# A change to a kernel

A Trainium2 kernel in Tile. Each change is traced through the code before it is run; then its result is given, and at the end why.

## The inputs

From the reference program:

~~~python
kernel_name = 'mk_decoder_postln_d1_seqx_r4_bd1d26'
~~~

The reference program's inputs, by name, type and shape:

~~~text
x: float32 [16, 256, 256]
ctx_1024: float32 [16, 256, 256]
L0_attn_wq: float32 [256, 256]
L0_attn_bq: float32 [256]
L0_attn_wk: float32 [256, 256]
L0_attn_bk: float32 [256]
L0_attn_wv: float32 [256, 256]
L0_attn_bv: float32 [256]
L0_attn_wo: float32 [256, 256]
L0_attn_bo: float32 [256]
L0_attn_w1: float32 [16, 256]
L0_attn_b1: float32 [256]
L0_attn_w2: float32 [256, 16]
L0_attn_b2: float32 [16]
L0_attn_hadamard: float32 [8, 8]
L0_attn_rot: float32 [16, 8, 3]
L0_xattn_wq1: float32 [16, 16, 16]
L0_xattn_wk1: float32 [16, 16, 16]
L0_xattn_wq2: float32 [16, 16, 16]
L0_xattn_wk2: float32 [16, 16, 16]
L0_xattn_wv: float32 [16, 16, 16]
L0_xattn_wo: float32 [256, 256]
L0_xattn_gain: float32 []
L0_ffn_router_w: float32 [256, 4]
L0_ffn_router_b: float32 [4]
L0_ffn_load_balancer: float32 [4]
L0_ffn_sw_w1: float32 [256, 1024]
L0_ffn_sw_w3: float32 [256, 1024]
L0_ffn_sw_w2: float32 [1024, 256]
L0_ffn_me_eq_w: float32 [256, 256]
L0_ffn_me_eq_b: float32 [256]
L0_ffn_me_wv: float32 [256, 256]
L0_ffn_me_bv: float32 [256]
L0_ffn_me_wo: float32 [256, 256]
L0_ffn_me_bo: float32 [256]
L0_ffn_me_c1w: float32 [256, 512]
L0_ffn_me_c1b: float32 [512]
L0_ffn_me_c2w: float32 [512, 256]
L0_ffn_me_c2b: float32 [256]
L0_ffn_ce_syn_w: float32 [256, 256]
L0_ffn_ce_syn_b: float32 [256]
L0_ffn_ce_wv: float32 [256, 256]
L0_ffn_ce_bv: float32 [256]
L0_ffn_ce_wo: float32 [256, 256]
L0_ffn_ce_bo: float32 [256]
L0_ffn_ce_n1g: float32 [256]
L0_ffn_ce_n1b: float32 [256]
L0_ffn_ce_f1w: float32 [256, 512]
L0_ffn_ce_f1b: float32 [512]
L0_ffn_ce_f2w: float32 [512, 256]
L0_ffn_ce_f2b: float32 [256]
L0_ffn_ce_n2g: float32 [256]
L0_ffn_ce_n2b: float32 [256]
L0_ffn_ce_gen_w: float32 [256, 256]
L0_ffn_ce_gen_b: float32 [256]
L0_ffn_ml_w1: float32 [256, 1024]
L0_ffn_ml_b1: float32 [1024]
L0_ffn_ml_w2: float32 [1024, 256]
L0_ffn_ml_b2: float32 [256]
~~~

## The kernel

This version passes the check below. Parts that the changes do not touch are left out, as marked.

~~~python
import math
from contextlib import ExitStack
import concourse.bass as bass
import concourse.tile as tile
from concourse import mybir
from concourse.masks import make_identity
from concourse._compat import with_exitstack
F32 = mybir.dt.float32
I32 = mybir.dt.int32
AF = mybir.ActivationFunctionType
ALU = mybir.AluOpType
AX = mybir.AxisListType
P = 128
B, S, D = 16, 256, 256
H, HD, NQ = 16, 16, 8
NT = B * S
NCH = NT // P
NPAIR = B // 2
TB = 2 * S
CPB = TB // P
FF = 1024
EPS = 1e-5
PSUM = bass.MemoryType.PSUM
ORDERED = {mybir.EngineType.PE, mybir.EngineType.Activation, mybir.EngineType.DVE}
class Plan:
    def __init__(self):
        self.due, self.jobs, self.now = {}, [], 0
    def at(self, t, fn, *args):
        self.due.setdefault(t, []).append((fn, args))
    def later(self, d, fn, *args):
        self.at(self.now + d, fn, *args)
    def job(self, first, last, fn, *args):
        self.at(first, self.jobs.append, (last, first, fn, args))
    def run(self, t):
        self.now = t
        while self.due.get(t):
            for fn, args in self.due.pop(t):
                fn(*args)
# ... lines 39 to 46 left out
def bc(ap, axis, n):
    shape = list(ap.shape)
    return ap.unsqueeze(axis).to_broadcast(shape[:axis] + [n] + shape[axis:])
@with_exitstack
def decoder_kernel(ctx: ExitStack, tc: tile.TileContext, a: dict, out: bass.AP):
    nc = tc.nc
    PE, DVE, ACT, POOL, SP = nc.tensor, nc.vector, nc.scalar, nc.gpsimd, nc.sync
# ... lines 54 to 57 left out
    tiny = ctx.enter_context(tc.tile_pool(name="tiny", bufs=3))
# ... lines 59 to 62 left out
        SP.dma_start(out=xs[:, q * CPB:(q + 1) * CPB, :], in_=x_v[:, q * CPB:(q + 1) * CPB, :])
    load_x(0)
    def mat(pool, key, n, eng=SP):
        k = a[key].shape[0]
        t = pool.tile([P, k // P, n], F32, tag=key, name=key)
        eng.dma_start(out=t, in_=a[key].rearrange("(c p) f -> p c f", p=P))
        return t
    def col(pool, key, eng=SP):
# ... lines 71 to 74 left out
    def row(pool, key, eng=SP):
# ... lines 76 to 79 left out
    def row_bc(pool, key, eng=SP):
# ... lines 81 to 84 left out
    def mm(out_, lhsT, rhs, start=True, stop=True):
        PE.matmul(out=out_, lhsT=lhsT, rhs=rhs, start=start, stop=stop)
# ... lines 87 to 91 left out
        for _ in range(3):
# ... lines 93 to 97 left out
    def layernorm(pool, src, dst):
# ... lines 99 to 105 left out
        DVE.tensor_scalar(ve, mv[:, :, 1], EPS, None, ALU.add)
        r = rsqrt(pool, ve, CPB)
        for c in range(CPB):
            DVE.tensor_scalar(
                dst[:, c, :], src[:, c, :], mv[:, c, 0:1], r[:, c:c + 1], ALU.subtract, ALU.mult
            )
    def norm(n):
# ... lines 113 to 117 left out
        POOL.tensor_scalar(ve, mv[:, 1:2], EPS, None, ALU.add)
        r = rsqrt(tiny, ve, 1, POOL)
        POOL.tensor_scalar(xs[:, n, :], xs[:, n, :], mv[:, 0:1], r, ALU.subtract, ALU.mult)
    def transposed(ps, sb, src, tag, eng):
        t = sb.tile([P, 2, TB], F32, tag=tag, name=tag)
        for c in range(2):
            pt = ps.tile([P, 512], F32, tag="sm", name="pt")
            for n in range(CPB):
                PE.transpose(pt[:, n * P:(n + 1) * P], src[:, n, c * P:(c + 1) * P], ident)
            if (eng + c) % 2:
                ACT.copy(t[:, c, :], pt)
# ... lines 129 to 131 left out
    wF = ctx.enter_context(tc.tile_pool(name="wF", bufs=1))
    fw = {}
    def ffn_small():
        for key, n in (("ce_f1w", 2 * D), ("ce_gen_w", D)):
            fw[key] = mat(wF, f"L0_ffn_{key}", n)
        for key in ("ce_f1b", "me_c1b", "ml_b1"):
            fw[key] = col(wF, f"L0_ffn_{key}", POOL)
        for key in ("ce_n1g", "me_c2b", "ce_gen_b", "ml_b2"):
            fw[key] = row_bc(wF, f"L0_ffn_{key}", POOL)
        xw = wF.tile([P, 2, D + 4], F32, tag="xw", name="xw")
        POOL.dma_start(out=xw[:, :, D:], in_=a["L0_ffn_router_w"].rearrange("(c p) f -> p c f", p=P))
# ... lines 143 to 149 stand in the diff
        mw = wF.tile([P, 2, 2 * D], F32, tag="mw", name="mw")
        mb = wF.tile([P, 4], F32, tag="mb", name="mb")
        rb = row_bc(wF, "L0_ffn_ce_f2b", POOL)
        return xw, xb, tri, mw, mb, rb
    def ffn_products(wH, w2, ps):
        fw["me_c1w"] = mat(wH, "L0_ffn_me_c1w", 2 * D)
# ... lines 156 to 162 stand in the diff
        cbo = row_bc(wH, "L0_ffn_ce_bo", POOL)
        n1b = row_bc(wH, "L0_ffn_ce_n1b", POOL)
        def turned(w):
            t = w2.tile([P, 2, D], F32, tag="turned", name="turned", bufs=1)
            pt = ps.tile([P, 512], F32, tag="sm", name="pt")
            for c in range(2):
                for k in range(2):
                    PE.transpose(
                        pt[:, (2 * c + k) * P:(2 * c + k + 1) * P], w[:, k, c * P:(c + 1) * P], ident
                    )
            DVE.tensor_copy(t.rearrange("p c n -> p (c n)"), pt)
            return t
        def product(w, v, n, o):
            wt = turned(w)
            yield
            for m in range(2):
                pp = ps.tile([P, 512], F32, tag="sm", name="pp")
                for c in range(2):
                    mm(pp[:, :n], wt[:, c, m * P:(m + 1) * P], v[:, c, :], c == 0, c == 1)
                DVE.tensor_copy(o[:, m, :n], pp[:, :n])
                yield
        yield
        m1 = wH.tile([P, 2, 2 * D], F32, tag="m1", name="m1")
        yield from product(fw["me_wo"], fw["me_c1w"], 2 * D, m1)
        yield
        turn("me_eq_w")
        m2 = wH.tile([P, 2, 2 * D], F32, tag="m2", name="m2")
        yield from product(fw["me_wv"], m1, 2 * D, m2)
        yield
        yield from product(fw["me_eq_w"], m2, 2 * D, mw)
        terms = [(w, v, c) for w, v in ((m2, "me_eq_b|"), (m1, "me_bv|"), (fw["me_c1w"], "me_bo|")) for c in range(2)]
        for f in range(4):
            pb = ps.tile([P, 512], F32, tag="sm", name="pb")
            for i, (w, v, c) in enumerate(terms):
                mm(pb[:, :1], w[:, c, f * P:(f + 1) * P], fw[v][:, c:c + 1], i == 0, i == len(terms) - 1)
            DVE.tensor_tensor(mb[:, f:f + 1], pb[:, :1], fw["me_c1b"][:, f:f + 1], ALU.add)
# ... lines 199 to 202 left out
        c1 = wH.tile([P, 2, 2 * D], F32, tag="m1", name="c1")[:, :, :D]
        yield from product(fw["ce_wv"], fw["ce_wo"], D, c1)
        for c in range(2):
            o = c1[:, c, c * P:(c + 1) * P]
            DVE.tensor_tensor(o, o, ident, ALU.add)
# ... lines 208 to 213 left out
        pb = ps.tile([P, 512], F32, tag="sm", name="pb")
        def rows_of(v):
            t = w2.tile([P, 2, D], F32, tag="turned", name="rowsof", bufs=1)[:, :, :P]
            DVE.tensor_copy(t, bc(fw[v], 2, P))
            return t
        for i, (v, w) in enumerate((("ce_syn_b|", c1), ("ce_bv|", ce_wo))):
            v = rows_of(v)
            for c in range(2):
                mm(pb[:, :D], v[:, c, :], w[:, c, :], (i, c) == (0, 0), (i, c) == (1, 1))
        DVE.tensor_tensor(xb[:, :D], pb[:, :D], cbo, ALU.add)
        yield
        pb = ps.tile([P, 512], F32, tag="sm", name="pb")
        for f in range(4):
            for c in range(2):
                mm(pb[:, f:f + 1], fw["ce_f1w"][:, c, f * P:(f + 1) * P], fw["ce_n1b|"][:, c:c + 1], c == 0, c == 1)
        DVE.tensor_tensor(fw["ce_f1b"], fw["ce_f1b"], pb[:, :4], ALU.add)
        pb = ps.tile([P, 512], F32, tag="sm", name="pb")
        v = rows_of("ce_n2b|")
        for c in range(2):
            mm(pb[:, :D], v[:, c, :], fw["ce_gen_w"][:, c, :], c == 0, c == 1)
        DVE.tensor_tensor(fw["ce_gen_b"], fw["ce_gen_b"], pb[:, :D], ALU.add)
        for w, g in (("ce_f1w", "ce_n1g|"), ("ce_gen_w", "ce_n2g|")):
            for c in range(2):
                DVE.tensor_scalar(fw[w][:, c, :], fw[w][:, c, :], fw[g][:, c:c + 1], None, ALU.mult)
        DVE.tensor_tensor(rb, rb, n1b, ALU.add)
    cmp_ = ExitStack()
    cm = cmp_.enter_context(tc.tile_pool(name="cm", bufs=1))
    vaug2 = []
    for k in range(2):
        v = cm.tile([P, CPB, H, 32], F32, tag=f"vaug{k}", name=f"vaug{k}")
        vaug2.append(v)
    tails, heads, folds = (ExitStack() for _ in range(3))
    right = ctx.enter_context(ExitStack())
    tl = tails.enter_context(tc.tile_pool(name="tl", bufs=1))
    dr = tails.enter_context(tc.tile_pool(name="drA", bufs=2, space=bass.MemoryType.DRAM))
    hd = heads.enter_context(tc.tile_pool(name="hd", bufs=1))
    ps = heads.enter_context(tc.tile_pool(name="psA", bufs=1, space=PSUM))
    pse = heads.enter_context(tc.tile_pool(name="psAe", bufs=1, space=PSUM))
    psb = heads.enter_context(tc.tile_pool(name="psAb", bufs=3, space=PSUM))
    wH = folds.enter_context(tc.tile_pool(name="wH", bufs=1, side="right"))
    w2 = folds.enter_context(tc.tile_pool(name="w2", bufs=1, side="right"))
    banks = [ps]
    LAST = 16 * NPAIR
    def first_attention():
        plan = Plan()
        wk = mat(hd, "L0_attn_wk", D)
        w1p = hd.tile([P, 2, D], F32, tag="w1p", name="w1p")
# ... lines 261 to 267 stand in the diff
        bq = col(hd, "L0_attn_bq", ACT)
        for q in range(1, NPAIR):
            load_x(q)
        bv, bo = (row_bc(hd, f"L0_attn_{n}", POOL) for n in ("bv", "bo"))
        xTs, qTs, sums16, ratios, rqTs, rqbs, zs, ovs, os_, ots, encs, pes = ({} for _ in range(12))
        def bank(name):
            return banks[0].tile([P, 512], F32, tag="sm", name=name)
        def turn_x(q, c):
            xq = xs[:, q * CPB:(q + 1) * CPB, :]
            xT = xTs[q, c] = hd.tile([P, TB], F32, tag="xT", name="xT", bufs=4)
            pt = bank("ptx")
            for n in range(CPB):
                PE.transpose(pt[:, n * P:(n + 1) * P], xq[:, n, c * P:(c + 1) * P], ident)
            DVE.tensor_copy(xT, pt)
            if c == 1:
                POOL.tensor_tensor(xq, xq, bc(bo, 1, CPB), ALU.add)
        def project(q, side, cc):
            w, bias = ((wk, bk), (wq, bq))[side]
            qT = qTs[q, side, cc] = hd.tile([P, TB], F32, tag="qT", name=f"qT{q}{side}", bufs=2)
            pq = bank("pq")
            for c in range(2):
                mm(pq, w[:, c, cc * P:(cc + 1) * P], xTs[q, c], c == 0, c == 1)
            DVE.tensor_scalar(qT, pq, bias[:, cc:cc + 1], None, ALU.add)
        def values(q, half):
            pv = bank("pv")
            for i in range(2):
                n = 2 * half + i
                for c in range(2):
                    mm(pv[:, i * D:(i + 1) * D], xTs[q, c][:, n * P:(n + 1) * P], wv[:, c, :], c == 0, c == 1)
            DVE.tensor_tensor(
                vaug2[q % 2][:, 2 * half:2 * half + 2, :, 0:16], pv.rearrange("p (n h d) -> p n h d", n=2, h=H),
                bc(bv.rearrange("p (h d) -> p h d", h=H), 1, 2), ALU.add,
            )
        def hidden(t):
            q, i = divmod(t, 16)
            side, cc, par, fc = i // 8, i // 4 % 2, i // 2 % 2, i % 2
            phs = [psb.tile([P, 2, 512], F32, tag="big", name="ph") for _ in range(2)]
            for g in (0, 2, 1, 3):
                r = slice(32 * g, 32 * g + 32)
                mm(phs[g // 2][:, g % 2, :], w1p[r, par, fc * P:(fc + 1) * P], qTs[q, side, cc][r, :])
            hs = []
            for gp in range(2):
                h = hd.tile([P, 2, 512], F32, tag="h", name="h", bufs=4)
                ACT.activation(h, phs[gp], AF.Tanh, bias=b1[:, fc:fc + 1])
                hs.append(h)
            return hs
        def outer(t, hs):
            q, i = divmod(t, 16)
            side, cc, u = i // 8, i // 4 % 2, i % 4
            par, fc = u // 2, u % 2
# ... lines 318 to 336 left out
        def rotate(q, side, ee):
# ... lines 338 to 340 left out
            for b in range(2):
                for cc in range(2):
                    mm(
                        pr[64 * cc:64 * cc + 64, b * S:(b + 1) * S], mix[:, cc, q, 1, :],
                        ee[cc][:, (1 - b) * S:(2 - b) * S], False, b == 1,
                    )
            sq = tl.tile([P, 512], F32, tag="sq", name=f"sq{q}{side}", bufs=2)
            ACT.activation(sq, pr, AF.Square)
            plan.job(plan.now + 1, plan.now + 1, norms, q, side, (sq,))
        def norms(q, side, sqs):
            p16 = bank("p16")[:, :CPB * H].rearrange("p (n h) -> p n h", h=H)
            for n in range(CPB):
                for i, sq in enumerate(sqs):
                    s = b16 if len(sqs) == 1 else selc[:, i, :]
                    mm(p16[:, n, :], sq[:, n * P:(n + 1) * P], s, i == 0, i == len(sqs) - 1)
            rc = tl.tile([P, CPB, H], F32, tag="rc", name=f"rc{q}{side}", bufs=2)
            DVE.reciprocal(rc, p16)
            ra = ratios[q, side] = tl.tile([P, CPB, H], F32, tag=f"ra{side}", name=f"ra{q}{side}", bufs=2)
            DVE.tensor_tensor(ra, p16, rc, ALU.mult)
            if side == 1:
                plan.job(plan.now + 1, plan.now + 1, queries, q)
        def queries(q):
            pw = bank("ptr")
            for n in range(CPB):
                PE.transpose(pw[:H, n * P:(n + 1) * P], ratios[q, 1][:, n, :], ident)
            rqT = tl.tile([H, 512], F32, tag="rqT", name="rqT", bufs=1)
            DVE.tensor_copy(rqT, pw[:H, :])
            rqTs[q] = dr.tile([H, 512], F32, tag="rqd", name="rqd")
            SP.dma_start(out=rqTs[q], in_=rqT)
            per = 1 if q < NPAIR - 1 else 2
            t0 = 16 * q + 25 if per == 1 else plan.now + 5
            for u in range(8):
                t = t0 + 2 * u // per
                plan.at(max(t - 4, plan.now + 1), spread, q, u)
                for gp in range(2):
                    plan.at(t + gp // per, scores, q, u, gp)
                    plan.at(t + gp // per + 1, exps, q, u, gp)
                tw = t + 1 // per + 2
                plan.job(tw, tw + 2, weigh, q, u)
        def spread(q, u):
            b, k = divmod(u, 4)
            rqbs[u] = tl.tile([P, 4, S], F32, tag="rqb", name="rqb", bufs=3)
            SP.dma_start(
                out=rqbs[u], in_=rqTs[q][4 * k:4 * k + 4, b * S:(b + 1) * S].partition_broadcast(P)
            )
# ... lines 386 to 396 stand in the diff
            for jc in range(2):
                for g in range(4):
                    mm(
                        po[32 * g:32 * g + 32, :S], vaug2[q % 2][:, 2 * b + jc, 4 * k + g, :],
# ... lines 401 to 407 stand in the diff
                    plan.job(plan.now + 1, plan.now + 4 + t, finish1, q, b, t)
        def finish1(q, b, t):
            pn = bank("pn")
            for k in range(4):
                PE.transpose(pn[:, k * P:(k + 1) * P], ovs[q, b, k][:, t * P:(t + 1) * P], ident)
            pn_v = pn.rearrange("p (h d) -> p h d", h=H)
            rd = tiny.tile([P, H], F32, tag="rd", name="rd")
            DVE.reciprocal(rd, pn_v[:, :, 16])
            DVE.tensor_tensor(os_[b][:, t], pn_v[:, :, 0:16], bc(rd, 2, HD), ALU.mult)
            if t == 1:
                plan.job(plan.now + 1, plan.now + 6, finish2, q, b)
        def finish2(q, b):
            pt = bank("pto")
# ... lines 421 to 423 left out
                    PE.transpose(pt[:, (2 * t + c) * P:(2 * t + c + 1) * P], of[:, c * P:(c + 1) * P], ident)
            ot = ots[b] = cm.tile([P, 2, 2, P], F32, tag="ot", name="ot", bufs=2)
            DVE.tensor_copy(ot.rearrange("p t c i -> p (t c i)"), pt)
            plan.job(plan.now + 1, plan.now + 6, finish3, q, b)
        def finish3(q, b):
            pf = bank("pf")
            for t in range(2):
                for c in range(2):
                    mm(pf[:, t * D:(t + 1) * D], ots[b][:, t, c, :], wo[:, c, :], c == 0, c == 1)
            n0 = q * CPB + 2 * b
            xv = xs[:, n0:n0 + 2, :]
# ... lines 435 to 440 stand in the diff
        POOL.affine_select(mask8, mask8, [[16, 8]], ALU.is_ge, 0.0, base=15, channel_multiplier=-1)
        mpar = hd.tile([P, 2], F32, tag="mpar", name="mpar")
# ... lines 443 to 526 stand in the diff
                if q:
                    plan.job(s0 - 6, s0 - 4 + c, turn_x, q, c)
            for side in range(2):
                for cc in range(2):
                    f = s0 + 8 * side + 4 * cc
                    if f:
                        plan.job(f - 3, f - 1, project, q, side, cc)
            for half in range(2):
                plan.job(*((s0 + 15, s0 + 24 + half) if q < NPAIR - 1 else (LAST - 2, 0)), values, q, half)
        last = [None]
        def step(t):
            plan.now = t
            hs = None
            if t < LAST:
                hs = hidden(t)
            plan.take()
            plan.run(t)
            if last[0] is not None:
                outer(t - 1, last[0])
            last[0] = hs
            plan.take()
        return plan, step, fold
    LAG = 3
    START, OPEN, LAST2 = -8, 6, 32 * NPAIR - 19
    units = [(q, b, k) for q in range(NPAIR) for b in range(2) for k in range(4)]
    sec, kT2, qp2, late = {}, [None, None], [None, None], []
    def cross_weights(wb):
        mask8 = wb.tile([P, 8], F32, tag="mask8", name="mask8b")
        POOL.memset(mask8, 1.0)
        POOL.affine_select(mask8, mask8, [[-16, 8]], ALU.is_ge, 0.0, base=0, channel_multiplier=1)
        POOL.affine_select(mask8, mask8, [[16, 8]], ALU.is_ge, 0.0, base=15, channel_multiplier=-1)
        mask4 = wb.tile([P, 4], F32, tag="mask4", name="mask4b")
        POOL.memset(mask4, 1.0)
        POOL.affine_select(mask4, mask4, [[-32, 4]], ALU.is_ge, 0.0, base=0, channel_multiplier=1)
        POOL.affine_select(mask4, mask4, [[32, 4]], ALU.is_ge, 0.0, base=31, channel_multiplier=-1)
        gain = sec["gain"] = wb.tile([P, 1], F32, tag="gain", name="gain")
        POOL.dma_start(out=gain, in_=a["L0_xattn_gain"].partition_broadcast(P))
        sec["woT"] = mat(wb, "L0_xattn_woT", D)
        for t in range(2):
            bd = wb.tile([P, 2, 8, 32], F32, tag=f"bda{t}", name=f"bda{t}")
# ... lines 567 to 572 stand in the diff
                raws.append(raw)
# ... lines 574 to 584 stand in the diff
                pe = banks[0].tile([P, 512], F32, tag="sm", name="pex")
                mm(pe[:, :P], turned[0], turned[1])
                DVE.tensor_scalar(
                    bd[:, cc, :, 0:HD], pe[:, :P].rearrange("p (a b) -> p a b", a=8), 0.25, None, ALU.mult
                )
                yield
        wvr = wb.tile([P, 4, HD], F32, tag="wvr", name="wvr")
        POOL.memset(wvr, 0.0)
        wv_v = a["L0_xattn_wvT"].rearrange("(k g d) e -> g d k e", k=4, g=4)
        for g in range(4):
            POOL.dma_start(out=wvr[32 * g:32 * g + HD], in_=wv_v[g])
        wvm = wb.tile([P, 4], F32, tag="wvm", name="wvm")
        DVE.tensor_reduce(wvm, wvr, AX.X, ALU.add)
        DVE.tensor_scalar(wvm, wvm, 1.0 / HD, None, ALU.mult)
        DVE.tensor_tensor(wvr, wvr, bc(wvm, 2, HD), ALU.subtract)
        wvp = sec["wvp"] = wb.tile([P, 4, 4, HD], F32, tag="wvp", name="wvp")
        for k in range(4):
            DVE.tensor_tensor(wvp[:, k], bc(wvr[:, k, :], 1, 4), bc(mask4, 2, HD), ALU.mult)
    def keys_queries(pool, k):
# ... lines 604 to 624 stand in the diff
            c = cxs[q].rearrange("p n (h d) -> p n h d", d=HD)
            POOL.tensor_copy(cxp[:, :, 4 * k:4 * k + 4, 0:16], c[:, :, 4 * k:4 * k + 4, :])
        def turn_keys(q, k):
            turned_keys.add((q, k))
            pt = bank("ptk")
            for n in range(CPB):
                PE.transpose(
                    pt[:, n * P:(n + 1) * P], cxp[:, n, 4 * k:4 * k + 4, :].rearrange("p g r -> p (g r)"), ident
                )
            ACT.copy(kT2[q % 2][:, k, :], pt)
        def turn_x(q, c):
# ... lines 636 to 648 stand in the diff
            pv = bank("pvb")
            for i in range(2):
                n = 2 * half + i
# ... lines 652 to 658 stand in the diff
            )
        def quarter(j, m):
            parts = []
# ... lines 662 to 668 stand in the diff
                        p1[:, gi, t, :], qp2[q % 2][r, k, b, t, ic * P:(ic + 1) * P],
                        kT2[q % 2][r, k, b * S:(b + 1) * S],
                    )
                parts.append(one)
            if j >= LAG:
                lq, lb, lk = units[j - LAG]
                jc, lgp = m // 2, 1 - m % 2
                p2 = [bank("p2").rearrange("p (t i) -> p t i", t=2) for _ in range(2)]
                def two(t, gi):
                    r = slice(32 * (2 * lgp + gi), 32 * (2 * lgp + gi) + 32)
                    j0 = lb * S + jc * P
                    mm(p2[gi][:, t, :], kT2[lq % 2][r, lk, j0:j0 + P], qp2[lq % 2][r, lk, lb, t, :])
                parts.append(two)
            for t in range(2):
                for gi in range(2):
                    for part in parts:
                        part(t, gi)
            if j < len(units):
                DVE.tensor_reduce(mpads[j % 2][:, 2 * gp:2 * gp + 2, :, ic], p1, AX.X, ALU.max, negate=True)
                if m == 3:
                    shift(j)
            if j >= LAG:
                e = es[j - LAG, jc, lgp] = cm.tile([P, 2, 2, S], F32, tag="z", name="e", bufs=6)
                for gi in range(2):
                    ACT.activation(e[:, gi], p2[gi], AF.Exp)
                if m == 3:
                    plan.at(4 * j + 4, weigh, j - LAG)
        def shift(j):
            q, b, k = units[j]
            st = wb.tile([32, P], F32, tag="st", name="st", bufs=2)
# ... lines 699 to 702 left out
            for g in range(4):
                row = qp2[q % 2][32 * g + 16:32 * g + 17, k, b].rearrange("o t (i s) -> o (t i) s", i=2)
                SP.dma_start(out=row, in_=st[4 * g:4 * g + 4, :])
        def weigh(j):
            q, b, k = units[j]
            po = bank("pob")
            for jc in range(2):
                for g in range(4):
                    mm(
                        po[32 * g:32 * g + 32, :], vaug2[q % 2][:, 2 * b + jc, 4 * k + g, :],
                        es[j, jc, g // 2][:, g % 2].rearrange("p t i -> p (t i)"), jc == 0, jc == 1,
                    )
            o = ovs[q, b, k] = cm.tile([P, 512], F32, tag="ov", name="ovTb", bufs=6)
            ACT.copy(o, po)
            if k == 3:
                t = plan.now
                os_[q, b] = cm.tile([P, 2, H, HD], F32, tag="o", name="ob", bufs=2)
                sqs[q, b] = late[0].tile([P, 2, H, HD], F32, tag="osq", name="osq")
                for i in range(4):
                    plan.job(t + 1 + i, t + 4 + i, finish1, q, b, i // 2, i % 2)
        def finish1(q, b, ic, t):
            o = os_[q, b]
            pn = bank("pn")
            for k in range(4):
                i0 = t * S + ic * P
                PE.transpose(pn[:, k * P:(k + 1) * P], ovs[q, b, k][:, i0:i0 + P], ident)
            pn_v = pn.rearrange("p (h d) -> p h d", h=H)
# ... lines 730 to 736 stand in the diff
                POOL.tensor_tensor(o[:, ic], oas[0], oas[1], ALU.subtract)
                POOL.tensor_tensor(sqs[q, b][:, ic], o[:, ic], o[:, ic], ALU.mult)
                if ic == 1:
                    plan.later(2, finish2, q, b)
        def finish2(q, b):
            var = tiny.tile([P, 2 * H], F32, tag="hv", name="hv")
            DVE.tensor_reduce(var, sqs[q, b].rearrange("p i h d -> p (i h) d"), AX.X, ALU.add)
            POOL.tensor_scalar(var, var, 1.0 / HD, EPS, ALU.mult, ALU.add)
            r = rsqrt(tiny, var, 2 * H, POOL)
            of = os_[q, b].rearrange("p i h d -> p (i h) d")
            POOL.tensor_tensor(of, of, bc(r, 2, HD), ALU.mult)
            plan.job(plan.now + 6, plan.now + 14, finish4, q, b)
        def finish4(q, b):
            pt = bank("pto")
            for ic in range(2):
                oc = os_[q, b][:, ic].rearrange("p h d -> p (h d)")
                for c in range(2):
                    PE.transpose(
                        pt[:, (2 * ic + c) * P:(2 * ic + c + 1) * P], oc[:, c * P:(c + 1) * P], ident
                    )
            ot = ots[b] = cm.tile([P, 2, 2, P], F32, tag="ot", name="otb", bufs=2)
            ACT.copy(ot.rearrange("p i c t -> p (i c t)"), pt)
            plan.job(plan.now + 2, plan.now + 8, finish5, q, b)
        def finish5(q, b):
# ... lines 761 to 781 stand in the diff
                        plan.job(f if q == 0 else f + 5, d - 3 + t, project, q, k // 2, t)
                plan.job(f, d, turn_keys, q, k)
            for half in range(2):
                plan.job(s0 + 10, s0 + 10 + half, values, q, half)
        for q in range(NPAIR):
            prepare(q)
        def step(t):
            plan.now = t
            j, m = t // 4, t % 4
            if 0 <= j < len(units) + LAG:
                quarter(j, m)
            plan.run(t)
            if t < -3 or m > 0:
                plan.take()
            else:
# ... lines 797 to 808 stand in the diff
                    assert False
# ... lines 810 to 826 stand in the diff
                stepA(ta)
            if t == OPEN:
                assert not any(fn.__name__ in ("scores", "norms", "queries") for d in planA.due.values() for fn, _ in d)
                tails.close()
                late.append(lefts.enter_context(tc.tile_pool(name="wB2", bufs=1, reuse_waits="tile")))
                keys_queries(late[0], 1)
            stepB(t)
            if t == LAST2:
# ... lines 835 to 841 stand in the diff
                    fw[key] = mat(wG, f"L0_ffn_{key}", n, ACT)
                    break
# ... lines 844 to 849 stand in the diff
        f2 = pools.enter_context(tc.tile_pool(name="f2", bufs=2, reuse_waits="tile"))
        f1 = pools.enter_context(tc.tile_pool(name="f1", bufs=1, reuse_waits="tile"))
        def wide(src, w, n, act, tag):
            t = f1.tile([P, n, TB], F32, tag=tag, name=tag)
            for f in range(n):
                pw = ps.tile([P, 512], F32, tag="sm", name="pw")
                for c in range(2):
                    mm(pw, w[:, c, f * P:(f + 1) * P], src[:, c, :], c == 0, c == 1)
                act(t[:, f, :], pw, f)
            return t
        def func(fn, bias):
            return lambda o, p, f: ACT.activation(o, p, fn, bias=bias[:, f:f + 1])
        def router(h2x, base):
# ... lines 863 to 866 left out
            DVE.tensor_tensor(gt, bc(lg, 2, 4), bc(lg, 3, 4), ALU.is_gt)
            DVE.tensor_tensor(eq, bc(lg, 2, 4), bc(lg, 3, 4), ALU.is_equal)
            DVE.tensor_tensor(eq, eq, bc(tri, 1, CPB), ALU.mult)
            DVE.tensor_tensor(gt, gt, eq, ALU.add)
            sel = tiny.tile([P, CPB, 4], F32, tag="sel", name="sel")
            DVE.tensor_reduce(sel, gt, AX.X, ALU.add)
# ... lines 873 to 875 left out
            DVE.tensor_tensor(lg, lg, bc(mx, 2, 4), ALU.subtract)
            ACT.activation(lg, lg, AF.Exp)
            DVE.tensor_tensor(lg, lg, sel, ALU.mult)
            DVE.tensor_reduce(mx, lg, AX.X, ALU.add)
            DVE.reciprocal(mx, mx)
            w = tiny.tile([P, CPB, 4], F32, tag="moe_w", name="moe_w")
            DVE.tensor_tensor(w, lg, bc(mx, 2, 4), ALU.mult)
            for n in range(CPB):
                for e, b in ((1, "me_c2b"), (2, "ce_gen_b"), (3, "ml_b2")):
                    t = f2.tile([P, D], F32, tag="wb", name="wb")
                    POOL.tensor_scalar(t, fw[b], w[:, n, e:e + 1], None, ALU.mult)
                    POOL.tensor_tensor(base[:, n, :], base[:, n, :], t, ALU.add)
            return w
        for q in range(NPAIR):
            xq = xs[:, q * CPB:(q + 1) * CPB, :]
            xT = transposed(ps, f2, xq, "xTf", q)
            h2x = f2.tile([P, CPB, D + 4], F32, tag="h2x", name="h2x")
            for n in range(CPB):
                pr = ps.tile([P, 512], F32, tag="sm", name="pr")
# ... lines 895 to 902 left out
                pa = ps.tile([P, 512], F32, tag="sm", name="pa")
                for c in range(2):
                    mm(pa, fw["sw_w1"][:, c, f * P:(f + 1) * P], xT[:, c, :], c == 0, c == 1)
                pb = ps.tile([P, 512], F32, tag="sm", name="pb")
# ... lines 907 to 916 left out
                pr = ps.tile([P, 512], F32, tag="sm", name="pr")
# ... lines 918 to 930 left out
                    pr = ps.tile([P, 512], F32, tag="sm", name="pr")
# ... lines 932 to 946 left out
def kernel(**inputs):
# ... lines 948 to 959 left out
    for name, v in laid.items():
        v = np.ascontiguousarray(v)
        arrays[f"in_{name}"] = v
        args[name] = nc.dram_tensor(f"in_{name}", v.shape, mybir.dt.from_np(v.dtype), kind="ExternalInput").ap()
# ... lines 964 to 968 left out
~~~

## The check

Each version is built for the chip and then run in the instruction-level simulator with its race detector on. The run must end, and the outputs must be finite and agree with the reference within bounds. A version can fail by a data race, a semaphore race, a deadlock, NaN or inf, wrong values, a read of memory that it has not written, or a refusal by the build. The simulator fills memory that was never written with NaN and refuses most reads of bytes that still belong to an earlier tile. Tile gives a tile its slot at its first write; tiles of one tag take their slots in the order in which the code first writes them, while other ready work may be reordered; a deadlock over slots is found when the kernel is built.

## Change 1, to the kernel above

~~~diff
--- before.py
+++ after.py
@@ -143,7 +143,7 @@
         xb = wF.tile([P, D + 4], F32, tag="xb", name="xb")
         POOL.dma_start(out=xb[:, D:], in_=a["L0_ffn_router_b"].partition_broadcast(P))
         lb = row_bc(wF, "L0_ffn_load_balancer", POOL)
-        DVE.tensor_tensor(xb[:, D:], xb[:, D:], lb, ALU.add)
+        POOL.tensor_tensor(xb[:, D:], xb[:, D:], lb, ALU.add)
         tri = wF.tile([P, 4, 4], F32, tag="tri", name="tri")
         POOL.memset(tri, 1.0)
         POOL.affine_select(tri, tri, [[1, 4], [-1, 4]], ALU.is_gt, 0.0, base=0, channel_multiplier=0)
@@ -156,7 +156,7 @@
         def turn(*keys):
             for key in keys:
                 fw[key] = w2.tile([P, 2, D], F32, tag="turn", name=key, bufs=2)
-                SP.dma_start(out=fw[key], in_=a[f"L0_ffn_{key}"].rearrange("(c p) f -> p c f", p=P))
+                POOL.dma_start(out=fw[key], in_=a[f"L0_ffn_{key}"].rearrange("(c p) f -> p c f", p=P))
         turn("me_wo", "me_wv")
         for key in ("ce_syn_b", "ce_bv", "me_eq_b", "me_bv", "me_bo", "ce_n1g", "ce_n1b", "ce_n2g", "ce_n2b"):
             fw[key + "|"] = col(wH, f"L0_ffn_{key}", POOL)
@@ -261,7 +261,7 @@
         for k in range(8):
             ACT.dma_start(out=w1p[16 * k:16 * k + 16, 1, :], in_=a["L0_attn_w1"])
         bk, b1 = (col(hd, f"L0_attn_{n}", ACT) for n in ("bk", "b1"))
-        rot = hd.tile([H, NQ, 3], F32, tag="rot", name="rot")
+        rot = wH.tile([H, NQ, 3], F32, tag="rot", name="rot")
         ACT.dma_start(out=rot, in_=a["L0_attn_rot"])
         wq, wv = (mat(hd, f"L0_attn_{n}", D) for n in ("wq", "wv"))
         wo = mat(cm, "L0_attn_wo", D)
@@ -386,11 +386,23 @@
         def scores(q, u, gp):
             b, k = divmod(u, 4)
             z = zs[u, gp] = cm.tile([P, 2, 2, S], F32, tag="z", name="z", bufs=6)
+            if q == NPAIR - 1 and gp == 1:
+                return
             h0 = 4 * k + 2 * gp
             rk = ratios[q, 0][:, 2 * b:2 * b + 2, h0:h0 + 2].rearrange("p j h -> p h j")
             DVE.tensor_tensor(z, bc(rqbs[u][:, 2 * gp:2 * gp + 2], 2, 2), bc(rk, 3, S), ALU.mult)
         def exps(q, u, gp):
-            ACT.activation(zs[u, gp], zs[u, gp], AF.Exp)
+            b, k = divmod(u, 4)
+            z = zs[u, gp]
+            if q < NPAIR - 1 or gp == 0:
+                ACT.activation(z, z, AF.Exp)
+                return
+            for g in range(2):
+                for jc in range(2):
+                    h = 4 * k + 2 + g
+                    ACT.activation(
+                        z[:, g, jc], rqbs[u][:, 2 + g], AF.Exp, scale=ratios[q, 0][:, 2 * b + jc, h:h + 1]
+                    )
         def weigh(q, u):
             b, k = divmod(u, 4)
             po = bank("po")
@@ -401,7 +413,10 @@
                         zs[u, g // 2][:, g % 2, jc, :], jc == 0, jc == 1,
                     )
             ov = ovs[q, b, k] = cm.tile([P, 512], F32, tag="ov", name="ovT", bufs=6)
-            DVE.tensor_copy(ov[:, :S], po[:, :S])
+            if q < NPAIR - 1:
+                DVE.tensor_copy(ov[:, :S], po[:, :S])
+            else:
+                ACT.copy(ov[:, :S], po[:, :S])
             if k == 3:
                 os_[b] = cm.tile([P, 2, H, HD], F32, tag="o", name="o", bufs=2)
                 for t in range(2):
@@ -435,6 +450,9 @@
             DVE.tensor_tensor(xv, pf.rearrange("p (i d) -> p i d", i=2), xv, ALU.add)
             for i in range(2):
                 plan.later(1 + i, norm, n0 + i)
+        for c in range(2):
+            turn_x(0, c)
+        project(0, 0, 0)
         mask8 = hd.tile([P, 8], F32, tag="mask8", name="mask8")
         POOL.memset(mask8, 1.0)
         POOL.affine_select(mask8, mask8, [[-16, 8]], ALU.is_ge, 0.0, base=0, channel_multiplier=1)
@@ -443,84 +461,87 @@
         DVE.tensor_reduce(mpar, mask8.rearrange("p (g t) -> p t g", t=2), AX.X, ALU.add)
         for par in range(2):
             DVE.tensor_scalar(w1p[:, par, :], w1p[:, 1, :], mpar[:, par:par + 1], None, ALU.mult)
-        for c in range(2):
-            turn_x(0, c)
-        project(0, 0, 0)
         b16 = tl.tile([P, H], F32, tag="b16", name="b16")
         POOL.memset(b16, 1.0)
         POOL.affine_select(b16, b16, [[-8, H]], ALU.is_ge, 0.0, base=0, channel_multiplier=1)
         POOL.affine_select(b16, b16, [[8, H]], ALU.is_ge, 0.0, base=7, channel_multiplier=-1)
-        b8 = hd.tile([P, 8], F32, tag="b8", name="b8")
-        DVE.tensor_copy(b8, b16.rearrange("p (h t) -> p h t", t=2)[:, :, 0])
-        selc = tl.tile([P, 2, H], F32, tag="selc", name="selc")
-        POOL.memset(selc, 0.0)
-        for cc in range(2):
-            DVE.tensor_copy(selc[:, cc, 8 * cc:8 * cc + 8], b8)
-        rep = hd.tile([H, 2, 8, 16], F32, tag="rep", name="rep")
+        rep = wH.tile([H, 2, 8, 16], F32, tag="rep", name="rep")
         POOL.memset(rep, 0.0)
         for cc in range(2):
             POOL.affine_select(
                 rep[:, cc], rep[:, cc], [[-1, 8], [0, 16]], ALU.not_equal, 1.0, base=-8 * cc, channel_multiplier=1
             )
-        selCS = hd.tile([P, 2, 8, 8], F32, tag="selCS", name="selCS")
+        selCS = wH.tile([P, 2, 8, 8], F32, tag="selCS", name="selCS")
         POOL.memset(selCS, 0.0)
         for k in range(2):
             POOL.affine_select(
                 selCS[:, k], selCS[:, k], [[-16, 8], [-1, 8]], ALU.not_equal, 1.0, base=-8 * k, channel_multiplier=1
             )
-        w2T = hd.tile([16, D], F32, tag="w2T", name="w2T")
+        b8 = wH.tile([P, 8], F32, tag="b8", name="b8")
+        selc = tl.tile([P, 2, H], F32, tag="selc", name="selc")
+        POOL.memset(selc, 0.0)
+        def halves():
+            DVE.tensor_copy(b8, b16.rearrange("p (h t) -> p h t", t=2)[:, :, 0])
+            for cc in range(2):
+                DVE.tensor_copy(selc[:, cc, 8 * cc:8 * cc + 8], b8)
+        w2T = wH.tile([16, D], F32, tag="w2T", name="w2T")
         ACT.dma_start(out=w2T, in_=a["L0_attn_w2T"])
-        b2 = hd.tile([16, 1], F32, tag="b2", name="b2")
+        b2 = wH.tile([16, 1], F32, tag="b2", name="b2")
         ACT.dma_start(out=b2, in_=a["L0_attn_b2"].unsqueeze(1))
-        hbd = hd.tile([16, 8, 16], F32, tag="hbd", name="hbd")
-        hb1 = hd.tile([16, 16], F32, tag="hb1", name="hb1")
+        hbd = wH.tile([16, 8, 16], F32, tag="hbd", name="hbd")
+        hb1 = wH.tile([16, 16], F32, tag="hb1", name="hb1")
         DVE.memset(hb1, 0.0)
         for k in range(2):
             ACT.dma_start(out=hb1[8 * k:8 * k + 8, 8 * k:8 * k + 8], in_=a["L0_attn_hadamard"])
-        DVE.tensor_copy(hbd, bc(hb1, 1, 8))
         w2p = hd.tile([P, 2, 2, 32], F32, tag="w2p", name="w2p")
         DVE.memset(w2p, 0.0)
-        for fc in range(2):
-            pw = ps.tile([P, 512], F32, tag="sm", name="pw")
-            mm(pw[:, :16], w2T[:, fc * P:(fc + 1) * P], hb1)
-            for par in range(2):
-                DVE.tensor_copy(w2p[:, fc, par, 16 * par:16 * par + 16], pw[:, :16])
         b2c = hd.tile([P, 1], F32, tag="b2c", name="b2c")
-        pw = ps.tile([P, 512], F32, tag="sm", name="pw")
-        mm(pw[:, :1], hbd.rearrange("p a b -> p (a b)"), b2)
-        DVE.tensor_copy(b2c, pw[:, :1])
-        ang = hd.tile([H, 2, 4], F32, tag="ang", name="ang")
-        DVE.tensor_scalar(ang[:, 1, :], rot[:, 0:4, 0], 0.5, None, ALU.mult)
-        DVE.tensor_scalar(ang[:, 0, :], ang[:, 1, :], math.pi / 2, None, ALU.add)
-        turns = hd.tile([H, 2, 4], F32, tag="turns", name="turns")
-        ROUND = 1.5 * 2.0**23
-        DVE.tensor_scalar(turns, ang, 1.0 / (2 * math.pi), ROUND, ALU.mult, ALU.add)
-        DVE.tensor_scalar(turns, turns, ROUND, None, ALU.subtract)
-        part = hd.tile([H, 2, 4], F32, tag="part", name="part")
-        for piece in (6.28125, 2 * math.pi - 6.28125):
-            DVE.tensor_scalar(part, turns, piece, None, ALU.mult)
-            DVE.tensor_tensor(ang, ang, part, ALU.subtract)
-        DVE.tensor_scalar(ang, ang, 3.1415925, -3.1415925, ALU.min, ALU.max)
-        cs = hd.tile([H, 2, 4], F32, tag="cs", name="cs")
-        ACT.activation(cs, ang, AF.Sin)
+        def second_layer():
+            DVE.tensor_copy(hbd, bc(hb1, 1, 8))
+            for fc in range(2):
+                pw = bank("pw")
+                mm(pw[:, :16], w2T[:, fc * P:(fc + 1) * P], hb1)
+                for par in range(2):
+                    DVE.tensor_copy(w2p[:, fc, par, 16 * par:16 * par + 16], pw[:, :16])
+            pw = bank("pw")
+            mm(pw[:, :1], hbd.rearrange("p a b -> p (a b)"), b2)
+            DVE.tensor_copy(b2c, pw[:, :1])
+        ang = wH.tile([H, 2, 4], F32, tag="ang", name="ang")
+        turns = wH.tile([H, 2, 4], F32, tag="turns", name="turns")
+        part = wH.tile([H, 2, 4], F32, tag="part", name="part")
+        cs = wH.tile([H, 2, 4], F32, tag="cs", name="cs")
+        def angles():
+            DVE.tensor_scalar(ang[:, 1, :], rot[:, 0:4, 0], 0.5, None, ALU.mult)
+            DVE.tensor_scalar(ang[:, 0, :], ang[:, 1, :], math.pi / 2, None, ALU.add)
+            ROUND = 1.5 * 2.0**23
+            DVE.tensor_scalar(turns, ang, 1.0 / (2 * math.pi), ROUND, ALU.mult, ALU.add)
+            DVE.tensor_scalar(turns, turns, ROUND, None, ALU.subtract)
+            for piece in (6.28125, 2 * math.pi - 6.28125):
+                DVE.tensor_scalar(part, turns, piece, None, ALU.mult)
+                DVE.tensor_tensor(ang, ang, part, ALU.subtract)
+            DVE.tensor_scalar(ang, ang, 3.1415925, -3.1415925, ALU.min, ALU.max)
+            ACT.activation(cs, ang, AF.Sin)
         mix = hd.tile([P, 2, 4, 2, 64], F32, tag="mix", name="mix")
         selC = selCS[:, 0].rearrange("p a b -> p (a b)")
         selS = selCS[:, 1].rearrange("p a b -> p (a b)")
         def mixers(cc):
             pw = ps.tile([P, 512], F32, tag="sm", name="pw")
             mm(pw[:, :8], rep[:, cc].rearrange("p a b -> p (a b)"), cs.rearrange("p a b -> p (a b)"))
-            csc = hd.tile([P, 8], F32, tag=f"csc{cc}", name="csc")
+            csc = wH.tile([P, 8], F32, tag=f"csc{cc}", name="csc")
             DVE.tensor_copy(csc, pw[:, :8])
             for i in range(4):
                 DVE.tensor_scalar(mix[:, cc, i, 0, :], selC, csc[:, i:i + 1], None, ALU.mult)
                 DVE.tensor_scalar(mix[:, cc, i, 1, :], selS, csc[:, 4 + i:5 + i], None, ALU.mult)
         for v in vaug2:
             POOL.memset(v[:, :, :, 16:32], 1.0)
+        plan.at(0, second_layer)
+        plan.at(2, angles)
+        plan.at(3, halves)
         for cc in range(2):
-            plan.at(4 + 4 * cc, mixers, cc)
+            plan.at(5 + 2 * cc, mixers, cc)
         def fold(steps, last):
             if next(steps, 0) is None:
-                plan.job(plan.now + 1, last + 2, fold, steps, last + 2)
+                plan.jobs.append((last + 2, plan.now, fold, (steps, last + 2)))
         for q in range(NPAIR):
             s0 = 16 * q
             for c in range(2):
@@ -567,6 +588,7 @@
             sec[f"bda{t}"] = bd
             POOL.memset(bd, 0.0)
             raws = []
+            scr = wb.tile([P, CPB, D], F32, tag="cx", name="scr")
             for key in (f"wq{t + 1}T", f"wk{t + 1}T"):
                 raw = wb.tile([P, 2, HD], F32, tag="raw" + key, name="raw" + key)
                 POOL.dma_start(out=raw, in_=a["L0_xattn_" + key].rearrange("(c p) e -> p c e", p=P))
@@ -574,11 +596,11 @@
             for cc in range(2):
                 turned = []
                 for i, raw in enumerate(raws):
-                    ex = wb.tile([P, 8, HD], F32, tag="ex", name="ex")
+                    ex = scr[:, 0, :P].rearrange("p (a b) -> p a b", a=8)
                     DVE.tensor_tensor(ex, bc(raw[:, cc, :], 1, 8), bc(mask8, 2, HD), ALU.mult)
                     pe = banks[0].tile([P, 512], F32, tag="sm", name="pex")
                     PE.transpose(pe[:, :P], ex.rearrange("p a b -> p (a b)"), ident)
-                    et = wb.tile([P, P], F32, tag=f"et{i}", name="et")
+                    et = scr[:, 1 + i, :P]
                     DVE.tensor_copy(et, pe[:, :P])
                     turned.append(et)
                     yield
@@ -604,21 +626,19 @@
         kT2[k] = pool.tile([P, 4, TB], F32, tag=f"kT{k}", name=f"kT{k}")
         qp2[k] = pool.tile([P, 4, 2, 2, S], F32, tag=f"qp{k}", name=f"qp{k}")
     def cross_attention(wb, r1, ps1):
-        cxp = r1.tile([P, CPB, H, 32], F32, tag="cxp", name="cxp")
+        cxp = wb.tile([P, CPB, H, 32], F32, tag="cxp", name="cxp")
         POOL.memset(cxp[:, :, :, 16:32], 0.0)
         POOL.memset(cxp[:, :, :, 16:17], 1.0)
         mpads = [wb.tile([P, 8, 2, 2], F32, tag=f"mpad{k}", name=f"mpad{k}") for k in range(2)]
         for mp in mpads:
             POOL.memset(mp, 0.0)
         plan = Plan()
-        bda = [sec["bda0"], sec["bda1"]]
-        gain, woT, wvp = sec["gain"], sec["woT"], sec["wvp"]
         turned_keys = set()
         cxs, xTs, es, ovs, oas, os_, sqs, ots = ({} for _ in range(8))
         def bank(name):
             return banks[0].tile([P, 512], F32, tag="sm", name=name)
         def load_keys(q):
-            cxs[q] = r1.tile([P, CPB, D], F32, tag="cx", name="cx")
+            cxs[q] = wb.tile([P, CPB, D], F32, tag="cx", name="cx")
             SP.dma_start(out=cxs[q], in_=ctx_v[:, q * CPB:(q + 1) * CPB, :])
         def spread_keys(q, k):
             assert q == 0 or (q - 1, k) in turned_keys
@@ -636,13 +656,13 @@
             pt = bank("ptx")
             for n in range(CPB):
                 PE.transpose(pt[:, n * P:(n + 1) * P], xs[:, q * CPB + n, c * P:(c + 1) * P], ident)
-            xTs[q, c] = r1.tile([P, TB], F32, tag="xTb", name="xTb", bufs=2)
+            xTs[q, c] = r1[0].tile([P, TB], F32, tag="xTb", name="xTb", bufs=2)
             ACT.copy(xTs[q, c], pt)
         def project(q, c, t):
             pps = [bank("pp") for _ in range(2)]
             for i, pp in enumerate(pps):
                 r = slice(64 * i, 64 * i + 64)
-                mm(pp, bda[t][r, c, 4 * i:4 * i + 4, :].rearrange("p a b -> p (a b)"), xTs[q, c][r, :])
+                mm(pp, sec[f"bda{t}"][r, c, 4 * i:4 * i + 4, :].rearrange("p a b -> p (a b)"), xTs[q, c][r, :])
             for i, pp in enumerate(pps):
                 ACT.copy(qp2[q % 2][:, 2 * c + i, :, t, :], pp.rearrange("p (b i) -> p b i", b=2))
         def values(q, half):
@@ -652,7 +672,7 @@
                 for k in range(4):
                     mm(
                         pv[:, i * D + 64 * k:i * D + 64 * k + 64], kT2[q % 2][:, k, n * P:(n + 1) * P],
-                        wvp[:, k].rearrange("p a b -> p (a b)"),
+                        sec["wvp"][:, k].rearrange("p a b -> p (a b)"),
                     )
             ACT.copy(
                 vaug2[q % 2][:, 2 * half:2 * half + 2, :, 0:16], pv.rearrange("p (n h d) -> p n h d", n=2, h=H)
@@ -662,7 +682,7 @@
             if j < len(units):
                 q, b, k = units[j]
                 ic, gp = m // 2, m % 2
-                p1 = ps1.tile([P, 2, 2, S], F32, tag="p1", name="p1")
+                p1 = ps1[0].tile([P, 2, 2, S], F32, tag="p1", name="p1")
                 def one(t, gi):
                     r = slice(32 * (2 * gp + gi), 32 * (2 * gp + gi) + 32)
                     mm(
@@ -730,7 +750,7 @@
             rd = tiny.tile([P, H], F32, tag="rd", name="rdb")
             DVE.reciprocal(rd, pn_v[:, :, 16])
             if t == 1:
-                DVE.tensor_scalar(rd, rd, gain, None, ALU.mult)
+                DVE.tensor_scalar(rd, rd, sec["gain"], None, ALU.mult)
             oas[t] = late[0].tile([P, H, HD], F32, tag="o2", name="o2", bufs=3)
             DVE.tensor_tensor(oas[t], pn_v[:, :, 0:16], bc(rd, 2, HD), ALU.mult)
             if t == 1:
@@ -761,21 +781,21 @@
             pf = bank("pf")
             for ic in range(2):
                 for c in range(2):
-                    mm(pf[:, ic * D:(ic + 1) * D], ots[b][:, ic, c, :], woT[:, c, :], c == 0, c == 1)
+                    mm(pf[:, ic * D:(ic + 1) * D], ots[b][:, ic, c, :], sec["woT"][:, c, :], c == 0, c == 1)
             xv = xs[:, q * CPB + 2 * b:q * CPB + 2 * b + 2, :]
             DVE.tensor_tensor(xv, pf.rearrange("p (i d) -> p i d", i=2), xv, ALU.add)
             for i in range(2):
                 plan.later(2 + i, norm, q * CPB + 2 * b + i)
         def prepare(q):
             s0 = 32 * q
-            plan.at(START if q == 0 else max(s0 - 50, START + 8), load_keys, q)
+            plan.at(START - 4 if q == 0 else max(s0 - 50, START + 8), load_keys, q)
             for k in range(4):
                 f, d = s0 - 32 + 4 * k, s0 + 4 * k - 4
                 if q == 0:
                     f = START
                 elif q == 1:
                     f = max(f, OPEN + k)
-                plan.at(f if q == 0 else f - 3, spread_keys, q, k)
+                plan.at(f - 2 + k if q == 0 else f - 3, spread_keys, q, k)
                 if k % 2 == 0:
                     plan.job(f, d - 6, turn_x, q, k // 2)
                     for t in range(2):
@@ -797,12 +817,12 @@
                 plan.take(2)
         return plan, step
     with ExitStack() as own:
+        own.enter_context(tc.manual_schedule(engines=ORDERED))
         planA, stepA, fold = first_attention()
         xw, xb, tri, mw, mb, rb = ffn_small()
         products = ffn_products(wH, w2, ps)
         planA.job(8, 30, fold, products, 30)
-        own.enter_context(tc.manual_schedule(engines=ORDERED))
-        FOLDED = 112
+        FOLDED = 64
         for t in range(LAST + 1):
             if t == FOLDED:
                 for _ in products:
@@ -810,17 +830,24 @@
                 folds.close()
                 wb = right.enter_context(tc.tile_pool(name="wB0", bufs=1, side="right", reuse_waits="tile"))
                 second = cross_weights(wb)
-                planA.job(t, t + 2, fold, second, t + 2)
+                planA.job(t + 1, t + 12, fold, second, t + 12)
             stepA(t)
-        for _ in second:
-            pass
+            if t == FOLDED + 8:
+                r1s_, ps1_ = [], []
+                planB, stepB = cross_attention(wb, r1s_, ps1_)
+            if t == LAST - 5:
+                for _ in second:
+                    assert False
+            if t >= FOLDED + 8 and t <= LAST:
+                planB.run(t - LAST - 1 + START)
         heads.close()
         r1s, lefts, psums = (ExitStack() for _ in range(3))
         r1 = r1s.enter_context(tc.tile_pool(name="wB1", bufs=1, side="right", reuse_waits="tile"))
         ps1 = psums.enter_context(tc.tile_pool(name="psB1", bufs=2, space=PSUM, reuse_waits="tile"))
         banks[0] = psums.enter_context(tc.tile_pool(name="psBs", bufs=4, space=PSUM, reuse_waits="tile"))
         keys_queries(r1, 0)
-        planB, stepB = cross_attention(wb, r1, ps1)
+        r1s_.append(r1)
+        ps1_.append(ps1)
         for t in range(START, 4 * len(units) + 52):
             ta = LAST + 1 + t - START
             if not planA.ended():
@@ -835,7 +862,7 @@
                 r1s.close()
                 wG = right.enter_context(tc.tile_pool(name="wG", bufs=1, side="right", reuse_waits="tile"))
                 weights = iter((
-                    ("sw_w1", FF), ("sw_w3", FF), ("ce_f2w", D), ("sw_w2", D), ("ml_w1", FF), ("me_c2w", D), ("ml_w2", D)
+                    ("sw_w1", FF), ("sw_w3", FF), ("ce_f2w", D), ("sw_w2", D), ("ml_w1", FF), ("me_c2w", D)
                 ))
             if t >= LAST2:
                 for key, n in weights:
@@ -844,6 +871,8 @@
         assert planA.ended() and planB.ended()
         psums.close()
         lefts.close()
+        wL = right.enter_context(tc.tile_pool(name="wL", bufs=1, side="right", reuse_waits="tile"))
+        fw["ml_w2"] = mat(wL, "L0_ffn_ml_w2", D)
     cmp_.close()
     with tc.tile_pool(name="psF", bufs=8, space=PSUM, reuse_waits="tile") as ps:
         pools = ExitStack()
~~~

### Trace

1. The hunks, in order.
- a. The `xb[:, D:] + lb` add moves from DVE to POOL.
- b. The `turn` loads (w2, tag `turn`, bufs=2) move from SP to POOL.
- c. `rot`, `rep`, `selCS`, `b8`, `w2T`, `b2`, `hbd`, `hb1`, `ang`, `turns`, `part`, `cs` and `csc` move from `hd` to `wH`.
- d. For q=7, gp=1, `scores` returns early and `exps` writes `z` with `scale=`.
- e. The `ov` copy for q=7 moves to ACT.
- f. `turn_x(0,c)` and `project(0,0,0)` move ahead of the masks.
- g. `second_layer`, `angles` and `halves` are planned at 0, 2 and 3, the mixers at 5 and 7.
- h. `fold` appends to `plan.jobs` directly.
- i. `scr` (wb, tag `cx`) replaces `ex` and `et`.
- j. `cxp` and `cx` move to `wb`; `sec[...]`, `r1[0]` and `ps1[0]` are looked up late.
- k. `load_keys(0)` is planned at -12, `spread_keys(0,k)` at -10+k.
- l. `manual_schedule` opens earlier, FOLDED=64, `cross_attention` is built at t=72, and `planB.run` runs inside loop A.
- m. `ml_w2` moves to a new pool `wL`.

2. Are a, b and e legal? `xb` and `lb` are SBUF and the `turn` loads are fp32 to fp32. `ACT.copy` reads PSUM `po`, which ACT may do. No POOL operand is in PSUM.

3. Hunk d: values and slots. The old `z[p,g,jc,s]` is `rqb[p,2gp+g,s] * ratios[p,2b+jc,h0+g]`, followed by Exp. With gp=1, h0+g = 4k+2+g = `h`, and the input is `rqbs[u][:, 2 + g]`. The Trainium skill, ScalarE: Activation LUTs, gives `func(scale*in + bias)` with a [128,1] pointer scale, so the value matches. The four activations fill all of `z`.
For q=7, per=2 and t=t0+u. `scores` for both gp runs at t, `exps` at t+1.
The first write of `z(u,1)` is now at t+1. Within step t0+1 the list follows insertion order: `exps(0,0)`, `exps(0,1)`, then `scores(1,0)`. The writes therefore come as z(0,0), z(0,1), z(1,0), the creation order. At u=7, `exps(7,1)` at t0+8 is last.

4. Is `rqb` (bufs=3) recycled before its later read? `queries` runs at now=N, so t0=N+5. `spread(u)` is at N+1+u, `scores(u)` at N+5+u, `exps(u)` at N+6+u.
`spread(3)` at N+4 is the fourth tile and needs the slot of `rqb0`, whose last read was at N+5 and is now at N+6. The passing code already traced the write before the release, which disagrees with bufs=3 unless the DMA may simply wait. It may: SP is not in `ORDERED`.
Can the longer wait close a cycle? `spread(u+3)` waits on ACT `exps(u,1)`. DVE `scores(u+3,0)` waits on that DMA. ACT `exps(u,1)` needs `rqb(u)`, `ratios`, and the slot of `z(u-3,1)`, freed by PE `weigh(u-3)`, which needs `exps(u-3,·)`. None of these links points to a larger u. `rqbs` is keyed by u, so no handle is overwritten within q=7.

5. Hunk f. `turn_x` needs `xs`, `ident` and `bo`; `project` needs `wk` and `bk`. All are loaded above the moved lines.

6. Hunk g: who writes before the first read? `step(0)` runs `hidden(0)`, then `plan.run(0)`, which runs `second_layer`. `last[0]` is None at t=0, so `outer(0)` is first traced in step 1, after `w2p` and `b2c` are written.
`cs` is written at 2 and read by `mixers` at 5 and 7. `mix` was complete at 8 before and is complete at 7 now.
`selc` is filled at 3. `norms` for side 0 needs units 0..7 of `outer`, so it comes later than step 3. The bodies of `outer` and `rotate` are partly left out.
`bank` gives `banks[0]`, which is `ps`, the same single bank as before.

7. Hunk c: lifetime and space. The last read of the moved tiles is at t=7; `folds.close()` is at 64. The bytes move between pools that are open together until then.

8. Hunks h and l: does `products` finish by t=64? Otherwise `assert False` fires. The tuple has the `(last, first, fn, args)` form used in `job`. `take` is left out.
Visible yields: 1+3+1+3+1+3 = 12, then `product` c1 3, `xb` 1, so 16, plus those in lines 199–202 and 208–213, about 28 calls. Each call moves the deadline by 2 from 30, so call 28 has deadline 84. The job is requeued at once, and there are two takes a step over steps 8..63, 112 in all. Ordinary jobs number about 25 per 16 steps, roughly 85 with the backlog, leaving about 27 or more. The margin cannot be settled without `take`.
`second` has 2×2×3 = 12 yields and a final call, with deadlines from 76 to 100, all ahead of the check at 123.

9. Hunk i. `scr` is made per t with tag `cx`, bufs=1. `ex` is written into `scr[:,0,:P]` and transposed. `et` for i=0,1 goes to rows 1 and 2, both written before `mm(pe, turned[0], turned[1])`. At cc=1 the rewrite follows the reads in trace order within one tile. Unwritten parts of `scr` are never read.
The tag order is scr(0), scr(1), then `cxs[0]`. `load_keys(0)` is at planB time -12, that is t = -12+137 = 125, after the assert at 123 that `second` is exhausted.

10. `planB.run(t-137)` covers -65..-9. It fires `load_keys(0)` at t=125, `spread_keys(0,0)` at 127 and `(0,1)` at 128. `stepB` fires k=2,3 at -8 and -7. These touch only `cx` and `cxp` in `wb`, so the empty `r1` and `ps1` lists are not indexed before the appends.
Is `turn_keys(0,k)` traced before its spread? Jobs are queued at -8. At -8 `plan.take()` takes one job, and a second take sits in left-out lines. Deadlines are turn_x0 -10, project -7 and -6, turn_keys0 -4, and turn_keys3 8. k=3 is spread at -7, long before its job ranks first.
`cxp` columns 16:32 are memset at t=72.

11. Space. `wb` now lives from t=64 and gains `cxp` 4×16×32×4 = 8192 B and `cx` 4096 B. It loses `ex` and `et`, 1536 B. It replaces `wH` and `w2`, where `m1`, `m2` and `me_c1w` alone are 12288 B. The total cannot be formed from the printed lines.

12. Hunk l ordering. Setup code now runs in traced order on PE, ACT and DVE. Each setup instruction reads data traced earlier, and the bank users alternate write and read. `fw["me_eq_w"]` waits on a POOL queue for a `turn` slot. It is traced after product 1 has read `me_wo`, so it waits only on earlier PE work.

13. Hunk m. `wL` opens on the right above `wG`, and the key is set before the FFN. The matrix leaves `wG`, so this hunk leaves the final total unchanged.

14. Weighing. No fault follows from the printed lines. The open risks are build-side: the `products` assert at 64, and space. The riskiest new access is the ACT read of `rqbs[u]` one step later. Its chain runs to smaller u, and `z[:, g, jc]` is fully written in tag order. The version is expected to pass.

Verdict before the run: it passes the check (chance of passing: 66 in 100).

### Result

The version passed the check. It also gave the right result on a Trainium2 chip.

## Why change 1 passed

A near version read memory that it had not written, or went out of bounds:

~~~text
RuntimeError: Attempt to read data for sbuf tensor mix_204 (id: 41) accessed memory that's uninitialized
~~~

From that version to this one:

~~~diff
--- before.py
+++ after.py
@@ -539,5 +539,5 @@
         plan.at(3, halves)
         for cc in range(2):
-            plan.at(6 + 4 * cc, mixers, cc)
+            plan.at(5 + 2 * cc, mixers, cc)
         def fold(steps, last):
             if next(steps, 0) is None:
~~~

The exposed spot is the setup work planned in the step loop, whose steps this change moves: `mix` must be traced as written before `rotate` reads it. `mixers` fills one half per call, `mix[:, cc, i, 0, :]` and `mix[:, cc, i, 1, :]`, and the printed loop of `rotate` reads both halves, `mix[:, cc, q, 1, :]` for `cc in range(2)`.

The rule comes from the check and the message: a read traced before the first write of its bytes reads unwritten memory.

`plan.at(5 + 2 * cc, mixers, cc)` writes the halves at steps 5 and 7, after `angles` has written `cs` at step 2. The near version's `6 + 4 * cc` gives 6 and 10, and its run stopped on uninitialized `mix_204`. The kernel before the change used `4 + 4 * cc`, steps 4 and 8, and passed.

The message names the tensor, not the reader. Likely it is the cc=1 half, read by the first `rotate`: side 0 spans units 0 to 7, and `outer(7)` is traced in step 8 after `plan.run(8)`. A write at 8 or earlier precedes it; a write at 10 does not. The call of `rotate` is left out. On a chip the near version would likely multiply by stale SBUF bytes (not run).

The trace in hindsight. The forecast was right, for the right cause. Step 6 decided it: `mix` complete at 7 against 8 in the passing kernel. That comparison covers the cc=1 half. The cc=0 half moved later, from step 4 to step 5, and the same comparison covers it, since `rotate` reads both halves.

The count of 12 yields in step 8 stands: each `t` and `cc` yields twice in the `raws` loop and once after. Step 10 is false at "a second take sits in left-out lines": `plan.take(2)` is printed in the diff as the `else` branch of `if t < -3 or m > 0`, so it does not run at -8, where only `plan.take()` runs. The error did not touch the verdict.

Steps 6, 8 and 10 rested on left-out lines (`outer`, `rotate`, `take`); step 8's job counts were guesses. The pass settles the `products` assert at 64, the `second` assert at 123, the space left open in step 11, and the later `rqbs[u]` read of step 4.

To carry over. When setup work is deferred into planned steps of a traced loop, compare the step of the last write of each tile with the step at which its first reader is traced, for every slice that reader touches.
